# A change to a kernel

A Trainium2 kernel in raw Bass. Each change is traced through the code before it is run; then its result is given, and at the end why.

## The inputs

The reference program's inputs, by name, type and shape:

~~~text
dense_ctx: float32 [2048, 16]
ids: int32 [2048, 50]
tbl_0: float32 [125000, 16]
tbl_1: float32 [1000, 16]
tbl_2: float32 [125000, 16]
tbl_3: float32 [1000, 16]
tbl_4: float32 [125000, 16]
tbl_5: float32 [1000, 16]
tbl_6: float32 [1000, 16]
tbl_7: float32 [1000, 16]
tbl_8: float32 [1250, 16]
tbl_9: float32 [125000, 16]
tbl_10: float32 [125000, 16]
tbl_11: float32 [1250, 16]
tbl_12: float32 [12500, 16]
tbl_13: float32 [125000, 16]
tbl_14: float32 [1000, 16]
tbl_15: float32 [125000, 16]
tbl_16: float32 [1250, 16]
tbl_17: float32 [1000, 16]
tbl_18: float32 [125000, 16]
tbl_19: float32 [1250, 16]
tbl_20: float32 [1000, 16]
tbl_21: float32 [125000, 16]
tbl_22: float32 [1000, 16]
tbl_23: float32 [1250, 16]
tbl_24: float32 [125000, 16]
tbl_25: float32 [1250, 16]
tbl_26: float32 [12500, 16]
tbl_27: float32 [12500, 16]
tbl_28: float32 [12500, 16]
tbl_29: float32 [1000, 16]
tbl_30: float32 [1250, 16]
tbl_31: float32 [125000, 16]
tbl_32: float32 [125000, 16]
tbl_33: float32 [1000, 16]
tbl_34: float32 [12500, 16]
tbl_35: float32 [1250, 16]
tbl_36: float32 [1000, 16]
tbl_37: float32 [1250, 16]
tbl_38: float32 [1000, 16]
tbl_39: float32 [125000, 16]
tbl_40: float32 [1000, 16]
tbl_41: float32 [125000, 16]
tbl_42: float32 [1250, 16]
tbl_43: float32 [1250, 16]
tbl_44: float32 [1000, 16]
tbl_45: float32 [12500, 16]
tbl_46: float32 [12500, 16]
tbl_47: float32 [1250, 16]
tbl_48: float32 [1000, 16]
tbl_49: float32 [1250, 16]
W_top1: float32 [1241, 512]
b_top1: float32 [512]
W_top2: float32 [512, 256]
b_top2: float32 [256]
W_top3: float32 [256, 1]
~~~

## The kernel

This version passes the check below. Parts that the changes do not touch are left out, as marked.

~~~python
from contextlib import ExitStack
import numpy as np
import concourse.bass as bass
from concourse import mybir
F32 = mybir.dt.float32
F16 = mybir.dt.float16
I32 = mybir.dt.int32
U32 = mybir.dt.uint32
ALU = mybir.AluOpType
ACT = mybir.ActivationFunctionType
B = 2048
DIM = 16
NF = 50
ND = 16
TILE = 128
TPC = 4
CHUNK = TILE * TPC
NCH = B // CHUNK
NTILES = B // TILE
Q = 4
SPQ = TILE // Q
TWO = 2
STEP = 64
COLS = TILE // TWO
EVACS = 4
SLOTS = SPQ // TWO // EVACS
SCALE = 16.0
ROWS = [125000, 1000, 125000, 1000, 125000, 1000, 1000, 1000, 1250, 125000, 125000, 1250, 12500,
# ... lines 29 to 31 left out
SMALL_SIZES = (1000, 1250)
MED_SIZE = 12500
SMALL = [f for size in SMALL_SIZES for f in range(NF) if ROWS[f] == size]
NM = 2
MED = [f for f in range(NF) if ROWS[f] == MED_SIZE][:NM]
REST = [f for f in range(NF) if f not in SMALL and f not in MED]
BIG = MED + REST
NS, NB, NR = len(SMALL), len(BIG), len(REST)
GRP = 4
EVEN = NS - NS % GRP
FIELD = SMALL[:EVEN] + MED + SMALL[EVEN:] + REST
TP = 125
KS = [ROWS[f] // TP for f in SMALL]
KOFF = [sum(KS[:j]) for j in range(NS)]
KSUM = sum(KS)
KMAX = max(KS)
KM = MED_SIZE // TP
PR = 2
PRM = 4
MGRP = 2
NG = -(-NS // GRP)
NGM = NM // MGRP
TABLES = [range(q * GRP, min(NS, (q + 1) * GRP)) for q in range(NG)] + \
         [range(q * MGRP, (q + 1) * MGRP) for q in range(NGM)]
SLICES = [KS[q * GRP] // PR for q in range(NG)] + [KM // PRM] * NGM
SOFF = [sum(SLICES[:q]) for q in range(NG + NGM + 1)]
RING = 6
IDS_BUFS = 4
PICK_LAG = 6
assert all(KS[j] == PR * SLICES[j // GRP] for j in range(NS)) and len(MED) == NM
WSCALE = 64.0
ZSCALE = 16.0
JJ = NF // 2
JS = EVEN // 2
JM = NM // 2
WORDS = 2 * DIM
PICK_BITS = NS + 2 * NM
MED_HALF = MED_SIZE // PRM // 2
ST = 11
TOP = 5
PIECES = []
# ... lines 73 to 77 left out
TOP_P = _p
for _g in range(5):
    PIECES.append((ST * _g + 1, TOP, ST * _g, TOP, TOP_P + TOP * (_g // 2), TOP * (_g % 2)))
DENSE_P = TOP_P + 3 * TOP
DENSE_R = 2
DENSE_K = ND // DENSE_R
KP = DENSE_P + DENSE_R
NCOL = NF - 1
HID1, HID2 = 512, 256
N1, N2 = HID1 // 128, HID2 // 128
PLOADS = 4
PB = [sum(KS[:min(NS, i * GRP * NG // PLOADS)]) for i in range(PLOADS + 1)]
def groups_of(n):
    return range(NG if n == 0 else NG + NGM)
def slices_in(n):
    return SOFF[len(groups_of(n))]
FIRST_SLICE = [sum(slices_in(m) for m in range(n)) for n in range(NCH + 1)]
FIRST_GROUP = [sum(len(groups_of(m)) for m in range(n)) for n in range(NCH + 1)]
ORDER = [(n, q) for n in range(NCH) for q in groups_of(n)]
MORE = slices_in(1)
SLOT_AT = [-(-MORE * t // TPC) for t in range(TPC + 1)]
GROUP_POS = 8
EARLY = 11
MIDDLE = 13
def slice_of(s):
    q = next(q for q in range(NG + NGM) if s < SOFF[q + 1])
    return q, s - SOFF[q]
def slices_at(t, g):
    lo, hi = SLOT_AT[t], SLOT_AT[t + 1]
    return range(lo + (hi - lo) * g // GROUP_POS, lo + (hi - lo) * (g + 1) // GROUP_POS)
def end_of(o):
    n, q = ORDER[o]
    return FIRST_SLICE[n] + SOFF[q + 1]
def half_slot_of_end(o):
    n, q = ORDER[o]
    if n == 0:
        return 0
    at = SOFF[q + 1] - 1
    t = next(t for t in range(TPC) if at < SLOT_AT[t + 1])
    late = 2 * (at - SLOT_AT[t]) >= SLOT_AT[t + 1] - SLOT_AT[t]
    return 2 * ((n - 1) * TPC + t) + late
LOADS_FIRST = FIRST_GROUP[1] + IDS_BUFS
LOADS_AT = [[o for o in range(LOADS_FIRST, len(ORDER)) if half_slot_of_end(o - IDS_BUFS) == h]
            for h in range(2 * NTILES)]
IDS_COLS = NCH * NS * CHUNK // 128
IDSM_ROWS = (NCH - 1) * NM
IDSM_COLS = IDSM_ROWS * CHUNK // 128
MOVES = ((0, 1), (2, 3), (4, 5), (6, 7), (8,), (), (), ())
PIECE_INC = 16 * TWO * len(PIECES)
BIG_PIECES, CORNERS = PIECES[:6], PIECES[6:]
LAST_KS = (slice(0, 6), slice(6, ST))
FEED = 5
TURN_STEP, L2_STEP = 5, 7
L1_MM = ST * 3
ONE_K = ST - 1
LAG = 3
AHEAD = 8
PACE = 3
def fields_gathered(T):
    return range(0 if T < TPC else NM, NB)
def rows_gathered(T):
    return 16 * (NB + (T // TPC) * NR)
def build(nc, small, med, big, ids_small, ids_med, ids_sample, ids_big, dense, w1, w2, b2, w3, y):
    ctx = ExitStack()
    with ctx:
        def sb(name, shape, dt):
            return ctx.enter_context(nc.sbuf_tensor(name, shape, dt))
        def sem(name):
            return ctx.enter_context(nc.semaphore(name))
        ids16_dram = nc.dram_tensor("ids16_dram", (NCH * NS, CHUNK), F16).ap()
        ids16m_dram = nc.dram_tensor("ids16m_dram", (IDSM_ROWS, CHUNK), F16).ap()
        parts = sb("parts", [128, KSUM, 2, DIM], F16)
        parts_med = sb("parts_med", [128, NM, KM * 2 * DIM], F16)
        w1_sb = sb("w1_sb", [128, ST, 2, HID1], F16)
        w2_sb = sb("w2_sb", [128, N1, HID2], F32)
        w3_sb = sb("w3_sb", [128, HID2], F32)
        b2_sb = sb("b2_sb", [128, HID2], F32)
        identity = sb("identity", [128, 128], F32)
# ... lines 156 to 162 left out
        gidx = sb("gidx", [128, NTILES, NB], I32)
        emb = sb("emb", [128, TPC, NB, DIM], F32)
        split = sb("split", [128, TPC, JJ, 3, DIM, 2], F16)
        turned = sb("turned", [128, 2, SPQ, STEP], F16)
        turned2 = sb("turned2", [128, 2, SPQ, NF], F16)
# ... lines 168 to 170 left out
        z_parts = z_both[:, 1, :].bitcast(F16).rearrange("p (i s k b) -> p i s k b", i=2, s=2, b=TILE)
        h1 = sb("h1", [128, HID1], F32)
        h1_turned = sb("h1_turned", [128, N1, TILE], F32)
# ... lines 174 to 179 left out
        small_f32 = stage[:, 0:KSUM * DIM].rearrange("p (k d) -> p k d", d=DIM)
        def staged(after, cols):
            return (stage[:, after:after + cols].bitcast(I32), stage[:, after + cols:after + 2 * cols].bitcast(I32),
                    stage[:, after + 2 * cols:after + 2 * cols + cols // 2].bitcast(F16))
# ... lines 184 to 186 left out
        def med_parts(m):
            return parts_med[:, m, :].rearrange("p (k s d) -> p k s d", s=2, d=DIM)
        gram_ps = ctx.enter_context(nc.psum_tensor("gram_ps", [128, Q, 512], F32))
        look_ps = ctx.enter_context(nc.psum_tensor("look_ps", [128, 2, 512], F32))
        start_banks = (look_ps, gram_ps[:, 0:2, :])
        hid_ps = ctx.enter_context(nc.psum_tensor("hid_ps", [128, HID1], F32))
        mid_ps = ctx.enter_context(nc.psum_tensor("mid_ps", [128, N1, TILE], F32))
        out_ps = mid_ps[:, 0:N2, :].rearrange("p n b -> p (n b)")
        ids_in = sem("ids_in")
        sample_in = sem("sample_in")
        small_in = [sem(f"small_in{i}") for i in range(PLOADS)]
        med_in = [sem(f"med_in{i}") for i in range(NM)]
        pairs_made = sem("pairs_made")
        ids_cast = sem("ids_cast")
# ... lines 201 to 210 left out
        gathered = [sem(f"gathered{t}") for t in range(TPC)]
# ... lines 212 to 220 left out
        dve_step = sem("dve_step")
        turned_ready = sem("turned_ready")
        gram_done = sem("gram_done")
        gram_copied = sem("gram_copied")
# ... lines 225 to 227 left out
        z_hi = sem("z_hi")
        z_split = sem("z_split")
        packed = [sem(f"packed{h}") for h in range(2)]
        packs_begun = sem("packs_begun")
        dense_in = [sem(f"dense_in{i}") for i in range(2)]
        mlp_done = sem("mlp_done")
        mlp_copied = sem("mlp_copied")
        offsets_made = sem("offsets_made")
        identity_made = sem("identity_made")
        biased = sem("biased")
        scored = sem("scored")
        corners_in = sem("corners_in")
        y_turned = sem("y_turned")
        y_copied = sem("y_copied")
        y_out = sem("y_out")
        def piece_of(piece, T, a):
            r0, nr, c0, ncol, p0, k0 = piece
            return (z[p0:p0 + nr, T % 2, a, k0:k0 + ncol, :].rearrange("p k b -> p (k b)"),
                    gram[a * STEP + r0:a * STEP + r0 + nr, T % 2, c0 * COLS:(c0 + ncol) * COLS])
        def products(T):
            return z[0:KP, T % 2, :, :, :].rearrange("p a k b -> p k a b")
        def halves(T, x):
            return z_parts[0:KP, T % 2, x, :, :].rearrange("p k (a b) -> p k a b", a=TWO)
        def evacuation(T, e, a):
            at = slice(a * STEP, a * STEP + NF)
            n = COLS // EVACS
            src = gram_ps[at, :, 0:SLOTS * TWO * NF].rearrange("p k (b a j) -> p a j k b", a=TWO, j=NF)
            out = gram[at, T % 2, :].rearrange("p (j b) -> p j b", b=COLS)[:, :, e * n:(e + 1) * n]\
                .rearrange("p j (k b) -> p j k b", k=Q)
            return out, src[:, a, 0:NCOL]
        block = ctx.enter_context(nc.Block())
        @block.sync
        def _(sp):
            def load_ids_bc(o):
                n, q = ORDER[o]
                cnt = len(TABLES[q])
                if q < NG:
# ... lines 265 to 268 left out
                if o >= IDS_BUFS:
                    sp.wait_ge(onehot_ready, end_of(o - IDS_BUFS))
                sp.dma_start(ids_bc[:, o % IDS_BUFS, 0:cnt, :], src.unsqueeze(0).broadcast_to([128, cnt, CHUNK]))\
                  .then_inc(ids_bc_in[o % IDS_BUFS], 16)
            def load_sample_ids(n):
                if n > 0:
                    sp.wait_ge(picked, FIRST_GROUP[n])
                sp.dma_start(odd[:, :, :], ids_sample[n, :, :, :]).then_inc(sample_in, 16)
            def pack(T, sides=range(TWO), pieces=PIECES):
                if T >= 2:
                    sp.wait_ge(z_split, T - 1)
                sp.sem_inc(packs_begun, 1)
                sp.dma_start(z[DENSE_P:KP, T % 2, :, 0:DENSE_K, :].rearrange("p a k b -> p a (k b)"),
                             dense[:, T, :, :]).then_inc(dense_in[T % 2], 16)
                sp.wait_ge(gram_copied, TWO * EVACS * (T + 1))
                for a in sides:
                    for piece in pieces:
                        out, src = piece_of(piece, T, a)
                        sp.dma_start(out, src).then_inc(packed[T % 2], 16)
            sp.dma_start(ids_i32, ids_small).then_inc(ids_in, 16)
            sp.dma_start(idm_i32, ids_med).then_inc(ids_in, 16)
            sp.dma_start(small_f32[:, 0:PB[1], :], small[:, 0:PB[1], :]).then_inc(small_in[0], 16)
            sp.wait_ge(ids_cast, 1)
            sp.dma_start(ids16_dram.rearrange("r s -> (r s)").rearrange("(p n) -> p n", p=128), ids16).then_inc(ids_saved, 16)
            sp.wait_ge(ids_saved, 16)
            for q in range(IDS_BUFS):
                load_ids_bc(q)
# ... lines 296 to 324 left out
        def _(pool):
            def pace(T, f):
                fields = fields_gathered(T)
                if T < LAG:
                    i = T * NB + f
                    if i > AHEAD and f % PACE == 0:
                        pool.wait_ge(onehot_used, i - AHEAD)
                    return
                for e in range(EVACS):
                    if f == fields[e * len(fields) // EVACS] and EVACS * (T - LAG) + e > 0:
                        pool.wait_ge(gram_done, EVACS * (T - LAG) + e)
            def gathers(T):
                if T >= TPC:
                    pool.wait_ge(emb_read, T + 1 - TPC)
                for f in fields_gathered(T):
                    pace(T, f)
                    pool.indirect_dma_start(
                        emb[:, T % TPC, f, :], None, big[f],
                        bass.IndirectOffsetOnAxis(ap=gidx[:, T, f:f + 1], axis=0)).then_inc(gathered[T % TPC], 16)
            for s in range(len(SMALL_SIZES)):
                k = SMALL_SIZES[s] // TP // PR
                nc.gpsimd.iota(rows[0:TP, s, 0:k], [[1, k]], base=0, channel_multiplier=k,
                               allow_small_or_imprecise_dtypes=True)
            nc.gpsimd.iota(rows_med[0:TP, :], [[1, KM // PRM]], base=-MED_HALF, channel_multiplier=KM // PRM,
                           allow_small_or_imprecise_dtypes=True).then_inc(rows_made, 1)
            nc.gpsimd.iota(offsets[:, :], [[1, 128]], base=0, channel_multiplier=-1,
                           allow_small_or_imprecise_dtypes=True).then_inc(offsets_made, 1)
            pool.wait_ge(gidx_first, 16)
            gathers(0)
            pool.wait_ge(gidx_rest, 16)
            for T in range(1, NTILES):
                gathers(T)
            last = NTILES - 1
            pool.wait_ge(z_split, last - 1)
            pool.wait_ge(gram_copied, TWO * EVACS * NTILES)
            for a in range(TWO):
                for piece in CORNERS:
                    out, src = piece_of(piece, last, a)
                    pool.dma_start(out, src).then_inc(corners_in, 16)
        @block.vector
        def _(dve):
            def compare(n, q, k):
                o = FIRST_GROUP[n] + q
                s = FIRST_SLICE[n] + SOFF[q] + k
                if k == 0:
                    dve.wait_ge(ids_bc_in[o % IDS_BUFS], 16 * (o // IDS_BUFS + 1))
                if s >= RING:
                    dve.wait_ge(onehot_used, s - RING + 1)
                cnt = len(TABLES[q])
                if q < NG:
# ... lines 375 to 398 left out
                    def bit(at, width):
                        return odd[:, :, at:at + MGRP].rearrange("p t a -> p a t").unsqueeze(3)\
                            .broadcast_to([128, MGRP, TPC, width])
# ... lines 402 to 408 left out
            def find_odd(n):
                dve.wait_ge(sample_in, n * 16 + 16)
                nc.vector.tensor_scalar(odd[:, :, 0:NS + NM], odd[:, :, 0:NS + NM], 1, None, ALU.bitwise_and)
                nc.vector.tensor_scalar(odd[:, :, NS + NM:], odd[:, :, NS + NM:], 2, None, ALU.bitwise_and)\
                    .then_inc(odd_made, 1)
            def compare_and_pick(n, s):
                if s == RING:
                    find_odd(n)
                compare(n, *slice_of(s))
                for q in groups_of(n):
                    if s == SOFF[q + 1] + PICK_LAG:
                        pick(n, q)
            def last_picks(n):
                for q in groups_of(n):
                    if SOFF[q + 1] + PICK_LAG >= slices_in(n):
                        pick(n, q)
            def split_products(T):
                dve.wait_ge(z_hi, T + 1)
                for a in range(TWO):
                    last = nc.vector.scalar_tensor_tensor(halves(T, 1)[:, :, a, :], products(T)[:, :, a, :], ZSCALE,
                                                          halves(T, 0)[:, :, a, :], ALU.mult, ALU.subtract)
                last.then_inc(z_split, 1)
            def split_last(i):
                T, ks = NTILES - 1, LAST_KS[i]
                dve.wait_ge(z_hi, T + 1 + i)
                for a in range(TWO):
                    last = nc.vector.scalar_tensor_tensor(halves(T, 1)[:, ks, a, :], products(T)[:, ks, a, :], ZSCALE,
                                                          halves(T, 0)[:, ks, a, :], ALU.mult, ALU.subtract)
                last.then_inc(z_split, 1)
            def rows_by_parity(T):
                t = T % TPC
                runs = [(NM + 1 - a, NB, JS + JM + 1 - a, JJ, a) for a in range(2)]
                if T < TPC:
                    runs += [(a, NM, JS, JS + JM, a) for a in range(2)]
                return [(emb[:, t, f0:f1:2, :], split[:, t, j0:j1, 0, :, a], split[:, t, j0:j1, 1, :, a])
                        for f0, f1, j0, j1, a in runs]
            def split_rows(T):
                t = T % TPC
                dve.wait_ge(gathered[t], rows_gathered(T))
                for e, hi, lo in rows_by_parity(T):
                    last = nc.vector.tensor_scalar(hi, e, SCALE, None, ALU.mult)
                last.then_inc(dve_step, 1)
                dve.wait_ge(dve_step, 2 * T + 1)
                for e, hi, lo in rows_by_parity(T):
                    last = nc.vector.scalar_tensor_tensor(lo, e, SCALE, hi, ALU.mult, ALU.subtract)
                last.then_inc(emb_read, 1)
                known = JS + (JM if T >= TPC else 0)
                if t == 0:
                    dve.wait_ge(moved, FIRST_GROUP[T // TPC + 1])
                    nc.vector.tensor_copy(
                        split[:, :, 0:known, 2, :, :].rearrange("p t j d a -> p t j (d a)"),
                        split[:, :, 0:known, 0, :, :].rearrange("p t j d a -> p t j (d a)"))
                nc.vector.tensor_copy(
                    split[:, t, known:JJ, 2, :, :].rearrange("p j d a -> p j (d a)"),
                    split[:, t, known:JJ, 0, :, :].rearrange("p j d a -> p j (d a)")).then_inc(dve_step, 1)
            def turn(T):
                dve.wait_ge(dve_step, 2 * T + 2)
                if T >= 2:
                    dve.wait_ge(gram_done, EVACS * (T - 1))
                src = split[:, T % TPC, :, :, :, :].rearrange("p j s d a -> p j (s d a)").bitcast(U32)
                for buf, w0 in ((turned, 0), (turned2, DIM)):
                    out = buf[:, T % 2, :, 0:NF].bitcast(U32).rearrange("p b j -> p j b")
                    nc.vector.transpose(out, src[:, :, w0:w0 + WORDS]).then_inc(turned_ready, 1)
            def copy_dots(T, e):
                if e == 0:
                    dve.wait_ge(packed[T % 2], PIECE_INC * (T // 2))
                dve.wait_ge(gram_done, EVACS * T + e + 1)
                out, src = evacuation(T, e, 1)
                nc.vector.tensor_scalar(out, src, 1.0 / (SCALE * SCALE), None, ALU.mult).then_inc(gram_copied, 1)
            def med_low(i):
                dve.wait_ge(med_hi, i + 1)
                home = med_parts(i)
                nc.vector.scalar_tensor_tensor(home[0:TP, :, 1, :],
                                               med_f32[i][0:TP, :].rearrange("p (k d) -> p k d", d=DIM), SCALE,
                                               home[0:TP, :, 0, :], ALU.mult, ALU.subtract).then_inc(med_lo, 1)
            def slot(T):
                n = T // TPC + 1
                mine = range(SLOT_AT[T % TPC], SLOT_AT[T % TPC + 1])
                for s in mine[:EARLY]:
                    compare_and_pick(n, s)
                if T >= 4:
                    score(T - 4)
                split_rows(T)
                turn(T)
                for s in mine[EARLY:MIDDLE]:
                    compare_and_pick(n, s)
                if T >= 2:
                    split_products(T - 2)
                for s in mine[MIDDLE:]:
                    compare_and_pick(n, s)
                if T % TPC == TPC - 1:
                    last_picks(n)
            def score(T):
                dve.wait_ge(mlp_done, 3 * T + 3)
                nc.vector.tensor_tensor(h2[:, :], out_ps, b2_sb[:, :], ALU.add).then_inc(biased, 1)
                dve.wait_ge(biased, T + 1)
                nc.vector.scalar_tensor_tensor(h2[:, :], h2[:, :], 0.0, w3_sb[:, :], ALU.max, ALU.mult,
                                               accum_out=y_sb[:, T:T + 1]).then_inc(scored, 1)
            nc.vector.memset(turned[:, :, :, NF:], 0.0)
            dve.wait_ge(offsets_made, 1)
            nc.vector.tensor_scalar(identity[:, :], offsets[:, :], 0.0, None, ALU.is_equal).then_inc(identity_made, 1)
            dve.wait_ge(ids_in, 32)
            nc.vector.tensor_scalar(pair_i32, ids_i32, 1, None, ALU.logical_shift_right)
            nc.vector.tensor_scalar(quad_i32, idm_i32, 2, None, ALU.logical_shift_right).then_inc(pairs_made, 1)
            dve.wait_ge(pairs_made, 1)
            nc.vector.tensor_copy(ids16, pair_i32).then_inc(ids_cast, 1)
            nc.vector.tensor_scalar(idm16, quad_i32, -float(MED_HALF), None, ALU.add).then_inc(ids_cast, 1)
            dve.wait_ge(rows_made, 1)
            for s in range(slices_in(0)):
                i = SOFF.index(s) * PLOADS // NG if s in SOFF and SOFF.index(s) * PLOADS % NG == 0 else None
# ... lines 519 to 528 left out
            for T in range((NCH - 1) * TPC):
                slot(T)
                if T == 0:
                    dve.wait_ge(w1_hi, NG // 2)
                    nc.vector.scalar_tensor_tensor(w1_sb[0:KP, :, 1, :], w1_f32[0:KP], WSCALE, w1_sb[0:KP, :, 0, :],
                                                   ALU.mult, ALU.subtract).then_inc(w1_lo, 1)
                    dve.wait_ge(w1_lo, 1)
                    for a in range(TWO):
                        nc.vector.memset(z[96:128, :, a, TOP:ONE_K, :], 0.0)
                        last = nc.vector.memset(z[96:128, :, a, ONE_K, :], 1.0)
                    last.then_inc(w1_ready, 1)
            first = (NCH - 1) * TPC
            score(first - 4)
            for T in range(first, NTILES):
                split_products(T - 2)
                if T > first:
                    score(T - 3)
                split_rows(T)
                turn(T)
                if T == first:
                    score(T - 3)
                if T == NTILES - 1:
                    split_products(T - 1)
                for e in range(EVACS):
                    copy_dots(T, e)
            score(NTILES - 3)
            for i in range(len(LAST_KS)):
                split_last(i)
            score(NTILES - 2)
            score(NTILES - 1)
        @block.tensor
        def _(pe):
            def look_up(n, s, banks=(look_ps,)):
                q, k = slice_of(s)
                o = FIRST_GROUP[n] + q
                at_ring = (FIRST_SLICE[n] + s) % RING
                if k == 0 and o >= len(banks):
                    pe.wait_ge(looked_ready, o + 1 - len(banks))
                pe.wait_ge(onehot_ready, FIRST_SLICE[n] + s + 1)
                bank = banks[o % len(banks)]
                for i, j in enumerate(TABLES[q]):
                    if q < NG:
                        width = PR * WORDS
                        half, side = i // 2, i % 2
                        moving = parts[0:TP, KOFF[j] + PR * k:KOFF[j] + PR * (k + 1), :, :]
                    else:
                        width = PRM * WORDS
                        half, side = i, 0
                        moving = med_parts(j)[0:TP, PRM * k:PRM * (k + 1), :, :]
                    for t in range(TPC):
                        at = (t * 2 + side) * width if q < NG else t * width
                        last = nc.tensor.matmul(
                            bank[:, half, at:at + width], onehot[0:TP, at_ring, i, t * TILE:(t + 1) * TILE],
                            moving.rearrange("p i s d -> p (i s d)"), start=(k == 0 and side == 0 and t == 0),
                            stop=(k == SLICES[q] - 1), skip_group_check=True)
                last.then_inc(onehot_used, 1)
            def dots(T, e):
                if e == 0:
                    pe.wait_ge(turned_ready, 2 * T + 2)
                if EVACS * T + e > 0:
                    pe.wait_ge(gram_copied, TWO * (EVACS * T + e))
                for i in range(SLOTS):
                    b = TWO * (SLOTS * e + i)
                    for buf in (turned, turned2):
                        for r in range(Q):
                            p = slice(32 * r, 32 * r + 32)
                            last = nc.tensor.matmul(
                                gram_ps[:, r, i * TWO * NF:(i + 1) * TWO * NF],
                                turned[p, T % 2, b:b + TWO, :].rearrange("p a m -> p (a m)"),
                                buf[p, T % 2, b:b + TWO, 0:NF], start=(buf is turned), stop=(buf is turned2))
                last.then_inc(gram_done, 1)
            def first_layer(T, i):
                k, (w, x) = i // 3, ((0, 0), (1, 0), (0, 1))[i % 3]
                return nc.tensor.matmul(hid_ps[:, :], z_parts[0:KP, T % 2, x, k, :], w1_sb[0:KP, k, w, :],
                                        start=(i == 0), stop=(i == L1_MM - 1))
            def mlp(T, g):
                if g < FEED:
                    if g == 0:
                        pe.wait_ge(z_split, T + 1)
                        if T >= 1:
                            pe.wait_ge(mlp_copied, 2 * T - 1)
                    for i in range(g * L1_MM // FEED, (g + 1) * L1_MM // FEED):
                        if T == NTILES - 1 and i == 3 * LAST_KS[1].start:
                            pe.wait_ge(z_split, T + 2)
                        last = first_layer(T, i)
                    if g == FEED - 1:
                        last.then_inc(mlp_done, 1)
                elif g == TURN_STEP:
                    if T == 0:
                        pe.wait_ge(identity_made, 1)
                    else:
                        pe.wait_ge(scored, T)
                    pe.wait_ge(mlp_copied, 2 * T + 1)
                    for n in range(N1):
                        last = nc.tensor.transpose(mid_ps[:, n, :], h1[:, n * 128:(n + 1) * 128], identity[:, :])
                    last.then_inc(mlp_done, 1)
                elif g == L2_STEP:
                    pe.wait_ge(mlp_copied, 2 * T + 2)
                    for n in range(N1):
                        last = nc.tensor.matmul(out_ps, h1_turned[:, n, :], w2_sb[:, n, :],
                                                start=(n == 0), stop=(n == N1 - 1))
                    last.then_inc(mlp_done, 1)
            def slot(T):
                for g in range(GROUP_POS):
                    if T >= 1 and g % 2 == 0:
                        dots(T - 1, g // 2)
                    if T >= 3:
                        mlp(T - 3, g)
                    if T < (NCH - 1) * TPC:
                        for s in slices_at(T % TPC, g):
                            if s == SOFF[NG] and T < TPC:
                                pe.wait_ge(med_lo, NM)
                            look_up(T // TPC + 1, s)
            for s in range(slices_in(0)):
                if s in SOFF:
                    pe.wait_ge(parts_ready, SOFF.index(s) * PLOADS // NG + 1)
                look_up(0, s, banks=start_banks)
            for T in range((NCH - 1) * TPC + 1):
                if T == TPC - 1:
                    pe.wait_ge(weights_in, 16 * 4)
                    pe.wait_ge(w1_ready, 1)
                slot(T)
            first = (NCH - 1) * TPC
            for g in range(L2_STEP):
                mlp(first - 2, g)
            for T in range(first, NTILES - 1):
                for e in range(EVACS):
                    dots(T, e)
                    if e == 0:
                        mlp(T - 2, L2_STEP)
                for g in range(L2_STEP):
                    mlp(T - 1, g)
            last = NTILES - 1
            mlp(last - 2, L2_STEP)
            for e in range(EVACS):
                dots(last, e)
                if e in (1, 2):
                    mlp(last - 1, e - 1)
            for g in range(2, GROUP_POS):
                mlp(last - 1, g)
            for g in range(GROUP_POS):
                mlp(last, g)
            pe.wait_ge(scored, NTILES)
            nc.tensor.transpose(hid_ps[0:NTILES, 0:TILE], y_sb[:, :], identity[:, :]).then_inc(y_turned, 1)
        @block.scalar
        def _(act):
            def copy_dots(T, e):
                if e == 0 and T >= 2:
                    act.wait_ge(packed[T % 2], PIECE_INC * (T // 2))
                if e == 0 and T < 2:
                    act.wait_ge(med_lo, NM)
                act.wait_ge(gram_done, EVACS * T + e + 1)
                for a in range(TWO if T < (NCH - 1) * TPC else 1):
                    out, src = evacuation(T, e, a)
                    nc.scalar.activation(out, src, ACT.Copy, scale=1.0 / (SCALE * SCALE)).then_inc(gram_copied, 1)
            def copy_lookups(n, q, banks=(look_ps,)):
                o = FIRST_GROUP[n] + q
                if n > 0:
                    act.wait_ge(moved, FIRST_GROUP[n - 1] + min(q, len(groups_of(n - 1)) - 1) + 1)
                act.wait_ge(onehot_used, end_of(o))
                bank = banks[o % len(banks)]
                if q >= NG:
                    src = bank[:, :, :]
                    out = looked_med[:, q - NG, :, :, :, :].rearrange("p a t i w -> p a (t i w)")
                elif len(TABLES[q]) == GRP:
                    src = bank[:, :, :]
                    out = looked[:, q, :, :, :, :, :].rearrange("p h t a i w -> p h (t a i w)")
                else:
                    src = bank[:, 0, :].rearrange("p (t w) -> p t w", t=TPC)[:, :, 0:PR * WORDS]
                    out = looked[:, q, 0, :, 0, :, :].rearrange("p t i w -> p t (i w)")
                nc.scalar.activation(out, src, ACT.Copy).then_inc(looked_ready, 1)
            def move(n, q):
# ... lines 701 to 716 left out
                last.then_inc(moved, 1)
            def split_products(T):
                act.wait_ge(packed[T % 2], PIECE_INC * (T // 2 + 1))
                act.wait_ge(dense_in[T % 2], 16 * (T // 2 + 1))
                if T >= 2:
                    act.wait_ge(mlp_done, 3 * (T - 2) + 1)
                nc.scalar.activation(halves(T, 0), products(T), ACT.Copy, scale=ZSCALE).then_inc(z_hi, 1)
            def split_last(i):
                T, ks = NTILES - 1, LAST_KS[i]
                if i == 0:
                    act.wait_ge(packed[T % 2], PIECE_INC * (T // 2 + 1) - 16 * TWO * len(CORNERS))
                    act.wait_ge(corners_in, 16 * TWO * len(CORNERS))
                    act.wait_ge(dense_in[T % 2], 16 * (T // 2 + 1))
                    act.wait_ge(mlp_done, 3 * (T - 2) + 1)
                nc.scalar.activation(halves(T, 0)[:, ks], products(T)[:, ks], ACT.Copy, scale=ZSCALE).then_inc(z_hi, 1)
            def pack(T, pieces):
                act.wait_ge(z_split, T - 1)
                act.wait_ge(gram_copied, TWO * EVACS * (T + 1))
                for piece in pieces:
                    out, src = piece_of(piece, T, 1)
                    act.dma_start(out, src).then_inc(packed[T % 2], 16)
            def copy_mlp(T, g):
                if g == FEED - 1:
                    act.wait_ge(mlp_done, 3 * T + 1)
                    nc.scalar.activation(h1[:, :], hid_ps[:, :], ACT.Relu, scale=1.0 / (WSCALE * ZSCALE))\
                        .then_inc(mlp_copied, 1)
                elif g == TURN_STEP + 1:
                    act.wait_ge(mlp_done, 3 * T + 2)
                    nc.scalar.activation(h1_turned[:, :, :], mid_ps[:, :, :], ACT.Copy).then_inc(mlp_copied, 1)
            def med_high(i):
                act.wait_ge(med_in[i], 16)
                if i > 0:
                    act.wait_ge(med_lo, i)
                nc.scalar.activation(med_parts(i)[0:TP, :, 0, :],
                                     med_f32[i][0:TP, :].rearrange("p (k d) -> p k d", d=DIM), ACT.Copy,
                                     scale=SCALE).then_inc(med_hi, 1)
            def slot(T):
                n = T // TPC + 1
                for g in range(GROUP_POS):
                    if g % 2 == 1 and T >= 1:
                        copy_dots(T - 1, g // 2)
                    if T >= 3:
                        copy_mlp(T - 3, g)
                    if T >= TPC and T % TPC == 0:
                        for q in MOVES[g]:
                            move(T // TPC, q)
                    if n < NCH:
                        for s in slices_at(T % TPC, g):
                            q, k = slice_of(s)
                            if k == SLICES[q] - 1:
                                copy_lookups(n, q)
                    if g == 4 and T >= 2:
                        split_products(T - 2)
# ... lines 770 to 789 left out
            for i in range(NM):
                med_high(i)
            act.wait_ge(ids_saved, 32)
            for T in range((NCH - 1) * TPC + 1):
                slot(T)
            first = (NCH - 1) * TPC
            for g in range(L2_STEP):
                copy_mlp(first - 2, g)
            for T in range(first, NTILES):
                for e in range(EVACS):
                    copy_dots(T, e)
                if T < NTILES - 1:
                    split_products(T - 1)
                if T == NTILES - 2:
                    pack(T, PIECES)
                    split_products(T)
                if T == NTILES - 1:
                    pack(T, BIG_PIECES)
                for g in range(L2_STEP):
                    copy_mlp(T - 1, g)
            for i in range(len(LAST_KS)):
                split_last(i)
            for g in range(GROUP_POS):
                copy_mlp(NTILES - 1, g)
            act.wait_ge(y_turned, 1)
            nc.scalar.activation(y_row, hid_ps[0:NTILES, 0:TILE], ACT.Copy).then_inc(y_copied, 1)
            act.wait_ge(y_copied, 1)
            act.dma_start(y, y_row).then_inc(y_out, 16)
            act.wait_ge(y_out, 16)
def pair_rows():
# ... lines 820 to 835 left out
def kernel(**inputs):
# ... lines 837 to 869 left out
    ap = {k: nc.dram_tensor(k, v.shape, mybir.dt.from_np(v.dtype), kind="ExternalInput").ap()
          for k, v in arrays.items()}
    y = nc.dram_tensor("y", (NTILES, TILE), F32, kind="ExternalOutput").ap()
# ... lines 873 to 878 left out
~~~

## The check

Each version is built for the chip and then run in the instruction-level simulator with its race detector on. The run must end, and the outputs must be finite and agree with the reference within bounds. A version can fail by a data race, a semaphore race, a deadlock, NaN or inf, wrong values, a read of memory that it has not written, or a refusal by the build. The simulator fills memory that was never written with NaN and refuses most reads of bytes that still belong to an earlier tile.

## Change 1, to the kernel above

~~~diff
--- before.py
+++ after.py
@@ -125,7 +125,11 @@
 MOVES = ((0, 1), (2, 3), (4, 5), (6, 7), (8,), (), (), ())
 PIECE_INC = 16 * TWO * len(PIECES)
 BIG_PIECES, CORNERS = PIECES[:6], PIECES[6:]
-LAST_KS = (slice(0, 6), slice(6, ST))
+LAST = NTILES - 1
+LAST_KS = (range(0, 6), range(6, ST))
+LAST_J = (JS + JM, JS + JM + 5, JJ)
+LAST_FIELDS = 2 * (LAST_J[1] - LAST_J[0]) - 1
+HALVES = 2 * EVACS
 FEED = 5
 TURN_STEP, L2_STEP = 5, 7
 L1_MM = ST * 3
@@ -236,6 +240,11 @@
         identity_made = sem("identity_made")
         biased = sem("biased")
         scored = sem("scored")
+        gathered_last = sem("gathered_last")
+        half_done = sem("half_done")
+        half_by_act = sem("half_by_act")
+        half_by_dve = sem("half_by_dve")
+        hid_by_dve = sem("hid_by_dve")
         corners_in = sem("corners_in")
         y_turned = sem("y_turned")
         y_copied = sem("y_copied")
@@ -255,6 +264,10 @@
             out = gram[at, T % 2, :].rearrange("p (j b) -> p j b", b=COLS)[:, :, e * n:(e + 1) * n]\
                 .rearrange("p j (k b) -> p j k b", k=Q)
             return out, src[:, a, 0:NCOL]
+        def half_evacuation(h, a):
+            out, src = evacuation(LAST, h // 2, a)
+            k = slice(Q // 2 * (h % 2), Q // 2 * (h % 2 + 1))
+            return out[:, :, k, :], src[:, :, k, :]
         block = ctx.enter_context(nc.Block())
         @block.sync
         def _(sp):
@@ -280,7 +293,11 @@
                 sp.sem_inc(packs_begun, 1)
                 sp.dma_start(z[DENSE_P:KP, T % 2, :, 0:DENSE_K, :].rearrange("p a k b -> p a (k b)"),
                              dense[:, T, :, :]).then_inc(dense_in[T % 2], 16)
-                sp.wait_ge(gram_copied, TWO * EVACS * (T + 1))
+                if T < LAST:
+                    sp.wait_ge(gram_copied, TWO * EVACS * (T + 1))
+                else:
+                    sp.wait_ge(half_by_act, HALVES)
+                    sp.wait_ge(half_by_dve, HALVES)
                 for a in sides:
                     for piece in pieces:
                         out, src = piece_of(piece, T, a)
@@ -336,11 +353,13 @@
             def gathers(T):
                 if T >= TPC:
                     pool.wait_ge(emb_read, T + 1 - TPC)
-                for f in fields_gathered(T):
+                fields = fields_gathered(T)
+                for f in fields:
+                    landed = gathered[T % TPC] if T < LAST or f < fields[LAST_FIELDS] else gathered_last
                     pace(T, f)
                     pool.indirect_dma_start(
                         emb[:, T % TPC, f, :], None, big[f],
-                        bass.IndirectOffsetOnAxis(ap=gidx[:, T, f:f + 1], axis=0)).then_inc(gathered[T % TPC], 16)
+                        bass.IndirectOffsetOnAxis(ap=gidx[:, T, f:f + 1], axis=0)).then_inc(landed, 16)
             for s in range(len(SMALL_SIZES)):
                 k = SMALL_SIZES[s] // TP // PR
                 nc.gpsimd.iota(rows[0:TP, s, 0:k], [[1, k]], base=0, channel_multiplier=k,
@@ -354,12 +373,12 @@
             pool.wait_ge(gidx_rest, 16)
             for T in range(1, NTILES):
                 gathers(T)
-            last = NTILES - 1
-            pool.wait_ge(z_split, last - 1)
-            pool.wait_ge(gram_copied, TWO * EVACS * NTILES)
+            pool.wait_ge(z_split, LAST - 1)
+            pool.wait_ge(half_by_act, HALVES)
+            pool.wait_ge(half_by_dve, HALVES)
             for a in range(TWO):
                 for piece in CORNERS:
-                    out, src = piece_of(piece, last, a)
+                    out, src = piece_of(piece, LAST, a)
                     pool.dma_start(out, src).then_inc(corners_in, 16)
         @block.vector
         def _(dve):
@@ -429,7 +448,7 @@
                                                           halves(T, 0)[:, :, a, :], ALU.mult, ALU.subtract)
                 last.then_inc(z_split, 1)
             def split_last(i):
-                T, ks = NTILES - 1, LAST_KS[i]
+                T, ks = LAST, slice(LAST_KS[i].start, LAST_KS[i].stop)
                 dve.wait_ge(z_hi, T + 1 + i)
                 for a in range(TWO):
                     last = nc.vector.scalar_tensor_tensor(halves(T, 1)[:, ks, a, :], products(T)[:, ks, a, :], ZSCALE,
@@ -469,6 +488,47 @@
                 for buf, w0 in ((turned, 0), (turned2, DIM)):
                     out = buf[:, T % 2, :, 0:NF].bitcast(U32).rearrange("p b j -> p j b")
                     nc.vector.transpose(out, src[:, :, w0:w0 + WORDS]).then_inc(turned_ready, 1)
+            def last_rows(x):
+                T, j0, j1 = LAST, LAST_J[x], LAST_J[x + 1]
+                t = T % TPC
+                if x == 0:
+                    dve.wait_ge(gathered[t], rows_gathered(T - TPC) + 16 * LAST_FIELDS)
+                else:
+                    dve.wait_ge(gathered_last, 16 * (NR - LAST_FIELDS))
+                runs = []
+                for a in range(2):
+                    first = max(j0, JS + JM + 1 - a)
+                    f0, f1 = (NM + 2 * (j - JS - JM) - 1 + a for j in (first, j1))
+                    runs.append((emb[:, t, f0:f1 - 1:2, :], split[:, t, first:j1, 0, :, a], split[:, t, first:j1, 1, :, a]))
+                for e, hi, lo in runs:
+                    last = nc.vector.tensor_scalar(hi, e, SCALE, None, ALU.mult)
+                last.then_inc(dve_step, 1)
+                dve.wait_ge(dve_step, 2 * (T + x) + 1)
+                for e, hi, lo in runs:
+                    nc.vector.scalar_tensor_tensor(lo, e, SCALE, hi, ALU.mult, ALU.subtract)
+                nc.vector.tensor_copy(
+                    split[:, t, j0:j1, 2, :, :].rearrange("p j d a -> p j (d a)"),
+                    split[:, t, j0:j1, 0, :, :].rearrange("p j d a -> p j (d a)")).then_inc(dve_step, 1)
+                dve.wait_ge(dve_step, 2 * (T + x) + 2)
+                if x == 0:
+                    dve.wait_ge(gram_done, EVACS * (T - 1))
+                    j0 = 0
+                src = split[:, t, j0:j1, :, :, :].rearrange("p j s d a -> p j (s d a)").bitcast(U32)
+                for buf, w0 in ((turned, 0), (turned2, DIM)):
+                    out = buf[:, T % 2, :, 2 * j0:2 * j1].bitcast(U32).rearrange("p b j -> p j b")
+                    nc.vector.transpose(out, src[:, :, w0:w0 + WORDS]).then_inc(turned_ready, 1)
+            def copy_half(h):
+                if h == 0:
+                    dve.wait_ge(packed[LAST % 2], PIECE_INC * (LAST // 2))
+                dve.wait_ge(half_done, h + 1)
+                out, src = half_evacuation(h, 1)
+                nc.vector.tensor_scalar(out, src, 1.0 / (SCALE * SCALE), None, ALU.mult).then_inc(half_by_dve, 1)
+            def relu(n0, out_ready):
+                cols = slice(n0 * 128, N1 * 128)
+                nc.vector.tensor_scalar(h1[:, cols], hid_ps[:, cols], 0.0, 1.0 / (WSCALE * ZSCALE), ALU.max, ALU.mult)\
+                    .then_inc(out_ready, 1)
+            def copy_turned(n0, out_ready):
+                nc.vector.tensor_copy(h1_turned[:, n0:, :], mid_ps[:, n0:, :]).then_inc(out_ready, 1)
             def copy_dots(T, e):
                 if e == 0:
                     dve.wait_ge(packed[T % 2], PIECE_INC * (T // 2))
@@ -499,7 +559,7 @@
                 if T % TPC == TPC - 1:
                     last_picks(n)
             def score(T):
-                dve.wait_ge(mlp_done, 3 * T + 3)
+                dve.wait_ge(mlp_done, 3 * T + (3 if T < LAST else 4))
                 nc.vector.tensor_tensor(h2[:, :], out_ps, b2_sb[:, :], ALU.add).then_inc(biased, 1)
                 dve.wait_ge(biased, T + 1)
                 nc.vector.scalar_tensor_tensor(h2[:, :], h2[:, :], 0.0, w3_sb[:, :], ALU.max, ALU.mult,
@@ -539,23 +599,34 @@
                     last.then_inc(w1_ready, 1)
             first = (NCH - 1) * TPC
             score(first - 4)
-            for T in range(first, NTILES):
-                split_products(T - 2)
-                if T > first:
-                    score(T - 3)
+            split_products(first - 2)
+            for T in range(first, LAST):
                 split_rows(T)
                 turn(T)
                 if T == first:
                     score(T - 3)
-                if T == NTILES - 1:
-                    split_products(T - 1)
                 for e in range(EVACS):
                     copy_dots(T, e)
-            score(NTILES - 3)
+                split_products(T - 1)
+                score(T - 2)
+            last_rows(0)
+            split_products(LAST - 1)
+            last_rows(1)
+            for h in range(HALVES):
+                copy_half(h)
+            dve.wait_ge(mlp_done, 3 * (LAST - 1) + 1)
+            relu(0, mlp_copied)
+            score(LAST - 2)
+            dve.wait_ge(mlp_done, 3 * (LAST - 1) + 2)
+            copy_turned(0, mlp_copied)
             for i in range(len(LAST_KS)):
                 split_last(i)
-            score(NTILES - 2)
-            score(NTILES - 1)
+            score(LAST - 1)
+            dve.wait_ge(mlp_done, 3 * LAST + 1)
+            relu(N1 // 2, hid_by_dve)
+            dve.wait_ge(mlp_done, 3 * LAST + 3)
+            copy_turned(N1 // 2, hid_by_dve)
+            score(LAST)
         @block.tensor
         def _(pe):
             def look_up(n, s, banks=(look_ps,)):
@@ -597,6 +668,54 @@
                                 turned[p, T % 2, b:b + TWO, :].rearrange("p a m -> p (a m)"),
                                 buf[p, T % 2, b:b + TWO, 0:NF], start=(buf is turned), stop=(buf is turned2))
                 last.then_inc(gram_done, 1)
+            def half_dots(h):
+                if h == 0:
+                    pe.wait_ge(turned_ready, 2 * LAST + 4)
+                    pe.wait_ge(gram_copied, TWO * EVACS * LAST)
+                elif h >= 2:
+                    pe.wait_ge(half_by_act, h - 1)
+                    pe.wait_ge(half_by_dve, h - 1)
+                for i in range(SLOTS):
+                    b = TWO * (SLOTS * (h // 2) + i)
+                    for buf in (turned, turned2):
+                        for r in range(Q // 2 * (h % 2), Q // 2 * (h % 2 + 1)):
+                            p = slice(32 * r, 32 * r + 32)
+                            last = nc.tensor.matmul(
+                                gram_ps[:, r, i * TWO * NF:(i + 1) * TWO * NF],
+                                turned[p, LAST % 2, b:b + TWO, :].rearrange("p a m -> p (a m)"),
+                                buf[p, LAST % 2, b:b + TWO, 0:NF], start=(buf is turned), stop=(buf is turned2))
+                last.then_inc(half_done, 1)
+            def last_mlp():
+                T = LAST
+                pe.wait_ge(mlp_copied, 2 * T - 1)
+                for i, ks in enumerate(LAST_KS):
+                    pe.wait_ge(z_hi, T + 1 + i)
+                    for k in ks:
+                        for w in range(2):
+                            nc.tensor.matmul(hid_ps[:, :], z_parts[0:KP, T % 2, 0, k, :], w1_sb[0:KP, k, w, :],
+                                             start=(k == 0 and w == 0), stop=False)
+                    pe.wait_ge(z_split, T + 1 + i)
+                    for k in ks:
+                        last = nc.tensor.matmul(hid_ps[:, :], z_parts[0:KP, T % 2, 1, k, :], w1_sb[0:KP, k, 0, :],
+                                                start=False, stop=(k == ST - 1))
+                last.then_inc(mlp_done, 1)
+                pe.wait_ge(scored, T)
+                for n in range(N1):
+                    if n == 0:
+                        pe.wait_ge(mlp_copied, 2 * T + 1)
+                    if n == N1 // 2:
+                        pe.wait_ge(hid_by_dve, 1)
+                    turn = nc.tensor.transpose(mid_ps[:, n, :], h1[:, n * 128:(n + 1) * 128], identity[:, :])
+                    if n % 2 == 1:
+                        turn.then_inc(mlp_done, 1)
+                for n in range(N1):
+                    if n == 0:
+                        pe.wait_ge(mlp_copied, 2 * T + 2)
+                    if n == N1 // 2:
+                        pe.wait_ge(hid_by_dve, 2)
+                    last = nc.tensor.matmul(out_ps, h1_turned[:, n, :], w2_sb[:, n, :],
+                                            start=(n == 0), stop=(n == N1 - 1))
+                last.then_inc(mlp_done, 1)
             def first_layer(T, i):
                 k, (w, x) = i // 3, ((0, 0), (1, 0), (0, 1))[i % 3]
                 return nc.tensor.matmul(hid_ps[:, :], z_parts[0:KP, T % 2, x, k, :], w1_sb[0:KP, k, w, :],
@@ -608,8 +727,6 @@
                         if T >= 1:
                             pe.wait_ge(mlp_copied, 2 * T - 1)
                     for i in range(g * L1_MM // FEED, (g + 1) * L1_MM // FEED):
-                        if T == NTILES - 1 and i == 3 * LAST_KS[1].start:
-                            pe.wait_ge(z_split, T + 2)
                         last = first_layer(T, i)
                     if g == FEED - 1:
                         last.then_inc(mlp_done, 1)
@@ -649,25 +766,31 @@
                     pe.wait_ge(w1_ready, 1)
                 slot(T)
             first = (NCH - 1) * TPC
-            for g in range(L2_STEP):
+            for e in range(EVACS):
+                dots(first, e)
+                mlp(first - 2, e)
+            for g in range(EVACS, GROUP_POS):
                 mlp(first - 2, g)
-            for T in range(first, NTILES - 1):
-                for e in range(EVACS):
-                    dots(T, e)
-                    if e == 0:
-                        mlp(T - 2, L2_STEP)
+            for T in range(first, LAST):
+                if T > first:
+                    for e in range(EVACS):
+                        dots(T, e)
                 for g in range(L2_STEP):
                     mlp(T - 1, g)
-            last = NTILES - 1
-            mlp(last - 2, L2_STEP)
-            for e in range(EVACS):
-                dots(last, e)
-                if e in (1, 2):
-                    mlp(last - 1, e - 1)
-            for g in range(2, GROUP_POS):
-                mlp(last - 1, g)
-            for g in range(GROUP_POS):
-                mlp(last, g)
+                if T < LAST - 1:
+                    mlp(T - 1, L2_STEP)
+            mlp(LAST - 1, 0)
+            mlp(LAST - 2, L2_STEP)
+            mlp(LAST - 1, 1)
+            done = 2 * L1_MM // FEED
+            for h in range(HALVES):
+                half_dots(h)
+                for i in range(done + (L1_MM - done) * h // HALVES, done + (L1_MM - done) * (h + 1) // HALVES):
+                    last = first_layer(LAST - 1, i)
+            last.then_inc(mlp_done, 1)
+            for g in range(FEED, GROUP_POS):
+                mlp(LAST - 1, g)
+            last_mlp()
             pe.wait_ge(scored, NTILES)
             nc.tensor.transpose(hid_ps[0:NTILES, 0:TILE], y_sb[:, :], identity[:, :]).then_inc(y_turned, 1)
         @block.scalar
@@ -681,6 +804,19 @@
                 for a in range(TWO if T < (NCH - 1) * TPC else 1):
                     out, src = evacuation(T, e, a)
                     nc.scalar.activation(out, src, ACT.Copy, scale=1.0 / (SCALE * SCALE)).then_inc(gram_copied, 1)
+            def copy_half(h):
+                if h == 0:
+                    act.wait_ge(packed[LAST % 2], PIECE_INC * (LAST // 2))
+                act.wait_ge(half_done, h + 1)
+                out, src = half_evacuation(h, 0)
+                nc.scalar.activation(out, src, ACT.Copy, scale=1.0 / (SCALE * SCALE)).then_inc(half_by_act, 1)
+            def last_mlp():
+                cols, ns = slice(0, HID1 // 2), slice(0, N1 // 2)
+                act.wait_ge(mlp_done, 3 * LAST + 1)
+                nc.scalar.activation(h1[:, cols], hid_ps[:, cols], ACT.Relu, scale=1.0 / (WSCALE * ZSCALE))\
+                    .then_inc(mlp_copied, 1)
+                act.wait_ge(mlp_done, 3 * LAST + 2)
+                nc.scalar.activation(h1_turned[:, ns, :], mid_ps[:, ns, :], ACT.Copy).then_inc(mlp_copied, 1)
             def copy_lookups(n, q, banks=(look_ps,)):
                 o = FIRST_GROUP[n] + q
                 if n > 0:
@@ -722,7 +858,7 @@
                     act.wait_ge(mlp_done, 3 * (T - 2) + 1)
                 nc.scalar.activation(halves(T, 0), products(T), ACT.Copy, scale=ZSCALE).then_inc(z_hi, 1)
             def split_last(i):
-                T, ks = NTILES - 1, LAST_KS[i]
+                T, ks = LAST, slice(LAST_KS[i].start, LAST_KS[i].stop)
                 if i == 0:
                     act.wait_ge(packed[T % 2], PIECE_INC * (T // 2 + 1) - 16 * TWO * len(CORNERS))
                     act.wait_ge(corners_in, 16 * TWO * len(CORNERS))
@@ -731,7 +867,11 @@
                 nc.scalar.activation(halves(T, 0)[:, ks], products(T)[:, ks], ACT.Copy, scale=ZSCALE).then_inc(z_hi, 1)
             def pack(T, pieces):
                 act.wait_ge(z_split, T - 1)
-                act.wait_ge(gram_copied, TWO * EVACS * (T + 1))
+                if T < LAST:
+                    act.wait_ge(gram_copied, TWO * EVACS * (T + 1))
+                else:
+                    act.wait_ge(half_by_act, HALVES)
+                    act.wait_ge(half_by_dve, HALVES)
                 for piece in pieces:
                     out, src = piece_of(piece, T, 1)
                     act.dma_start(out, src).then_inc(packed[T % 2], 16)
@@ -793,24 +933,26 @@
             for T in range((NCH - 1) * TPC + 1):
                 slot(T)
             first = (NCH - 1) * TPC
-            for g in range(L2_STEP):
-                copy_mlp(first - 2, g)
-            for T in range(first, NTILES):
+            for T in range(first, LAST):
+                if T > first:
+                    split_products(T - 1)
                 for e in range(EVACS):
                     copy_dots(T, e)
-                if T < NTILES - 1:
+                if T == first:
+                    for g in range(L2_STEP):
+                        copy_mlp(T - 2, g)
                     split_products(T - 1)
-                if T == NTILES - 2:
+                if T == LAST - 1:
                     pack(T, PIECES)
                     split_products(T)
-                if T == NTILES - 1:
-                    pack(T, BIG_PIECES)
                 for g in range(L2_STEP):
                     copy_mlp(T - 1, g)
+            for h in range(HALVES):
+                copy_half(h)
+            pack(LAST, BIG_PIECES)
             for i in range(len(LAST_KS)):
                 split_last(i)
-            for g in range(GROUP_POS):
-                copy_mlp(NTILES - 1, g)
+            last_mlp()
             act.wait_ge(y_turned, 1)
             nc.scalar.activation(y_row, hid_ps[0:NTILES, 0:TILE], ACT.Copy).then_inc(y_copied, 1)
             act.wait_ge(y_copied, 1)
~~~

### Trace

1. The hunks in order.
 - Constants: `LAST`=15, `LAST_KS` becomes ranges, `LAST_J`, `LAST_FIELDS`, `HALVES`=8.
 - Five semaphores: `gathered_last`, `half_done`, `half_by_act`, `half_by_dve`, `hid_by_dve`.
 - `half_evacuation`: slices of `gram_ps` and `gram`.
 - sync `pack`: new waits for tile 15.
 - pool: tile 15 gathers signal two semaphores; the corner DMAs wait on the half counts.
 - vector: `last_rows`, `copy_half`, `relu`, `copy_turned`, `score` count, reordered tail; touches `split`, `turned`, `turned2`, `gram`, `h1`, `h1_turned`, `hid_ps`, `mid_ps`.
 - tensor: `half_dots`, `last_mlp`, reordered tail; touches `gram_ps`, `hid_ps`, `mid_ps`.
 - scalar: `copy_half`, `last_mlp`, pack waits, reordered tail.

2. Constants. `MOVES` names groups 0 to 8, so NG=8 and NGM=1; the branch for a short table that reads only `bank[:, 0, :]` without a side fits a remainder of one, giving NS=29, JS=14, JM=1, NR=19, NB=21. Then `LAST_J`=(15, 20, 25) and `LAST_FIELDS`=9.

3. Do the gathers of tile 15 match `last_rows`? Fields are 2..20, and `f < fields[9]` sends 2..10 to `gathered[3]`. Part 0 waits `rows_gathered(11)` + 144, which counts those nine.
 For x=0, a=0: first=16, f 3:10:2 is 3,5,7,9 for j 16..19. For a=1: first=15, f 2:11:2 is 2,4,6,8,10 for j 15..19. Part 1 gives 11..19 and 12..20, five each, for j 20..24, and waits 160, which is ten fields. Shapes and bytes agree.

4. Counters in `last_rows`. `dve_step` is 30 after tile 14. Part 0 takes it to 31 and 32, part 1 to 33 and 34, against waits `2 * (T + x) + 1` and `+ 2`: 31, 32, 33, 34. `turned_ready` goes from 30 to 34, and `half_dots(0)` waits `2 * LAST + 4` = 34.
 Does the transpose read `lo` too early? The tensor_copy that signals follows the `lo` instructions on VectorE, which the Trainium skill (the tensor engine page) calls strict FIFO, and its completion is waited for. The overwrite of `turned[:, 1]` waits `gram_done` 56, so all dots of tile 13 are over. Column offsets 0 and 40 of F16 stay on 4-byte boundaries for the U32 view. `emb_read` stops at 15 while its highest wait is 12.

5. Tail order, searched for a cycle. PE: dots(12) mixed with mlp(10), mlp(11) with its L2 step, dots(13), mlp(12), dots(14), mlp(13) up to step 6.
 At T=12, DVE does `split_products(11)` then `score(10)`, waiting `mlp_done` 33, which mlp(10,7) gives before mlp(11,5) asks `scored` 11. At T=13, ACT does `split_products(12)` first; it needs pack(12), which needs `gram_copied` 104, reached at T=12. At T=14, `score(12)` needs 39, given by mlp(12,7). ACT's `split_products(14)` needs pack(14), which needs `gram_copied` 120, and DVE has issued its share by then.
 DVE's `split_products(LAST - 1)` raises `z_split` to 15, which mlp(14,0) needs before `half_dots`. No cycle shows in the printed lines; the middle of sync is left out.

6. `half_dots`. Half h uses banks 0,1 when even and 2,3 when odd. h=0 waits `gram_copied` 120, which covers h=1 too. h=2 waits both half counters at 1; h=7 at 6. Bank pair reuse is therefore ordered. ACT reads rows 0..49 and DVE rows 64..113, so quadrants 0,1 against 2,3. While one pair is read, PE writes the other pair. This part keeps engines apart by bank and quadrant. `gram[:, 1]` reuse waits `packed[1]` at seven packs.
 `first_layer(14, i)`: `done`=13, then 13+20h//8 up to 33, so all 33 matmuls run and `mlp_done` becomes 43.

7. Tile 14 evacuated by DVE: wait 43, `relu(0, mlp_copied)` gives 29; `score(13)` has 42 already; wait 44, `copy_turned(0, mlp_copied)` gives 30. ACT's own counts ended at 28, which PE awaited in mlp(13,7) before 43 could arise, so the mixed increments are ordered. Relu as max with 0 then a positive multiply gives the same value. PSUM reads to SBUF are legal for VectorE.

8. `last_mlp` sums: each k gets (x=0,w=0), (x=0,w=1), (x=1,w=0), the same three products as `first_layer`. `z_hi` waits 16 and 17, `z_split` waits 16 and 17; both are reached by `split_last`. `mlp_done`: L1 gives 46, the transposes n=1 and n=3 give 47 and 48, L2 gives 49; ACT waits 46, 47; DVE waits 46, 48, 49. `mlp_copied` gives 31 and 32. The counts close.

9. What shares a bank in `last_mlp`? `hid_ps` is [128, 512] F32, 2048 bytes a partition: one bank. At `mlp_done` 46 ACT starts `hid_ps[:, cols]` with columns 0..255 and DVE starts `relu(N1 // 2, hid_by_dve)` with columns 256..511. Both wait on the same value and neither on the other, and both cover all 128 partitions. The columns are disjoint but the bank and the quadrants are the same. The Trainium skill (PSUM) says two engines in one bank and quadrant collide even for reads at disjoint columns.

10. Is `mid_ps` ordered better? It is [128, 4, 128] F32, 4·128·4 = 2048 bytes: one bank again. PE does transposes n=0,1, raising 47; ACT then runs `nc.scalar.activation(h1_turned[:, ns, :], mid_ps[:, ns, :], ACT.Copy)`. PE's next wait before n=2 is `pe.wait_ge(hid_by_dve, 1)`, which DVE's relu supplies and which does not depend on ACT's second copy. So PE writes `mid_ps[:, 2:4]` while ACT reads `mid_ps[:, 0:2]`: a TensorE write against a ScalarE read in the same bank and all quadrants, unordered.

11. A third place: L2 n=0 waits only `mlp_copied` 32 (ACT's half). `out_ps` is `mid_ps[:, 0:N2, :]`, and DVE's `copy_turned(N1 // 2, hid_by_dve)` of `mid_ps[:, 2:4]` may still be reading; the `hid_by_dve` 2 wait stands only before n=2. PE's write and DVE's read meet in one bank.
 Does an earlier wait cover it? The old code waited `mlp_copied` for a full copy of `mid_ps` before L2, and the full h1 before transposing; the new halves drop exactly those orders. Byte ranges stay disjoint.

12. Remaining places. The final transpose into `hid_ps` waits `scored` 16, after all readers of `hid_ps`. Pool and sync corner and piece DMAs wait both half counters at 8, and the z buffer through `z_split` 14. These close.

13. Weighing: counts, field maps and deadlock order hold. The finding is PSUM bank sharing by two engines with no order, in `hid_ps` (read with read) and in `mid_ps` (PE write with ACT or DVE read). The first is met as soon as `mlp_done` reaches 46. Since the disjoint bytes remain, the forecast depends on the race detector working by bank, which the list of failures suggests. The forecast is a failure by a PSUM bank conflict.

Verdict before the run: it fails with a data race (chance of passing: 27 in 100).

### Result

The version failed with a data race.

~~~text
PsumBankConflict: PSUM bank conflict (core 0): Activation READ(hid_ps) and the earlier DVE READ(hid_ps) both use PSUM bank 6, partitions 0-31, and nothing orders them: the earlier instruction is DVE instruction #536 and engine Activation is only synchronized with DVE instructions through #533.
Prior Instruction I-2530 : DVE TensorScalarPtr wait:S[mlp_done]>=46 out=[dt.float32@h1_set+256:[[512, 128], [1, 256]]] in=[dt.float32@hid_ps_set+256:[[512, 128], [1, 256]], 0, 0.0009765625] op0=AluOpType.max reverse0=False op1=AluOpType.mult reverse1=False apply_transpose=False is_tensor_scalar_addr=False is_scalar_tensor_tensor=False is_tensor_tensor_scan=False negate_second_output=False  update:S[hid_by_dve]++1
Current Instruction I-8906 : ACT Activation wait:S[mlp_done]>=46 out=[dt.float32@h1_set:[[512, 128], [1, 256]]] in=[dt.float32@hid_ps_set:[[512, 128], [1, 256]], 0, 0.0009765625, 0] func=ActivationFunctionType.Relu  update:S[mlp_copied]++1
~~~

## Trying a fix

Step 9 found it: the message pairs ACT I-8906 with DVE I-2530 on bank 6, both at `mlp_done` 46, with ACT synchronized only through DVE #533, short of #536. Steps 10 and 11 name the same slip in `mid_ps`. DVE's halves need idle banks: `gram_ps` 0 and 1.

~~~diff
--- before.py
+++ after.py
@@ -526,8 +526,12 @@
             def relu(n0, out_ready):
                 cols = slice(n0 * 128, N1 * 128)
-                nc.vector.tensor_scalar(h1[:, cols], hid_ps[:, cols], 0.0, 1.0 / (WSCALE * ZSCALE), ALU.max, ALU.mult)\
+                src = gram_ps[:, 0, cols] if n0 > 0 else hid_ps[:, cols]
+                nc.vector.tensor_scalar(h1[:, cols], src, 0.0, 1.0 / (WSCALE * ZSCALE), ALU.max, ALU.mult)\
                     .then_inc(out_ready, 1)
             def copy_turned(n0, out_ready):
-                nc.vector.tensor_copy(h1_turned[:, n0:, :], mid_ps[:, n0:, :]).then_inc(out_ready, 1)
+                src = mid_ps[:, :, :]
+                if n0 > 0:
+                    src = gram_ps[:, 1, n0 * TILE:N1 * TILE].rearrange("p (n b) -> p n b", b=TILE)
+                nc.vector.tensor_copy(h1_turned[:, n0:, :], src).then_inc(out_ready, 1)
             def copy_dots(T, e):
                 if e == 0:
@@ -688,4 +692,6 @@
             def last_mlp():
                 T = LAST
+                low, high = slice(0, HID1 // 2), slice(HID1 // 2, HID1)
+                sides = ((hid_ps[:, low], low), (gram_ps[:, 0, high], high))
                 pe.wait_ge(mlp_copied, 2 * T - 1)
                 for i, ks in enumerate(LAST_KS):
@@ -693,10 +699,12 @@
                     for k in ks:
                         for w in range(2):
-                            nc.tensor.matmul(hid_ps[:, :], z_parts[0:KP, T % 2, 0, k, :], w1_sb[0:KP, k, w, :],
-                                             start=(k == 0 and w == 0), stop=False)
+                            for out, cols in sides:
+                                nc.tensor.matmul(out, z_parts[0:KP, T % 2, 0, k, :], w1_sb[0:KP, k, w, cols],
+                                                 start=(k == 0 and w == 0), stop=False)
                     pe.wait_ge(z_split, T + 1 + i)
                     for k in ks:
-                        last = nc.tensor.matmul(hid_ps[:, :], z_parts[0:KP, T % 2, 1, k, :], w1_sb[0:KP, k, 0, :],
-                                                start=False, stop=(k == ST - 1))
+                        for out, cols in sides:
+                            last = nc.tensor.matmul(out, z_parts[0:KP, T % 2, 1, k, :], w1_sb[0:KP, k, 0, cols],
+                                                    start=False, stop=(k == ST - 1))
                 last.then_inc(mlp_done, 1)
                 pe.wait_ge(scored, T)
@@ -706,5 +714,6 @@
                     if n == N1 // 2:
                         pe.wait_ge(hid_by_dve, 1)
-                    turn = nc.tensor.transpose(mid_ps[:, n, :], h1[:, n * 128:(n + 1) * 128], identity[:, :])
+                    out = mid_ps[:, n, :] if n < N1 // 2 else gram_ps[:, 1, n * TILE:(n + 1) * TILE]
+                    turn = nc.tensor.transpose(out, h1[:, n * 128:(n + 1) * 128], identity[:, :])
                     if n % 2 == 1:
                         turn.then_inc(mlp_done, 1)
~~~

ACT and DVE now read different banks, and PE's remaining writes avoid both. Reusing `gram_ps` is ordered: PE's wait for `mlp_copied` 29 follows DVE's `copy_half(7)`, and `z_hi` 16 follows ACT's. Each column keeps its products and their order; semaphore counts do not change. No PSUM is added. The remaining risks are the accumulation-group check on the split matmuls and a fault later in the tail that this one hid, both smaller than the evidence for passing. Chance of passing: 86 in 100.

The patched version passed the check.

The run confirms that the patched version passes as a whole; it was not run on a chip. The patch cures the fault: in tile 15, VectorE reads banks 0 and 1 of `gram_ps` and both engines keep their halves. It gives up full-width products: PE issues 66 half-width matmuls instead of 33 in the first layer. No run tested the `mid_ps` hunks alone, so they are not proven separately. The try's sentence that "PE's remaining writes avoid both" is too wide: the second layer still writes `mid_ps` and the final transpose still writes `hid_ps`, both read by ScalarE, and PE's waits order those writes after the reads.

## Why change 1 failed

The Trainium skill (PSUM) states the rule by bank and 32-partition quadrant, reads against reads included; disjoint columns do not help. In the kernel before the change, `copy_mlp` on ScalarE read all of `hid_ps`, so one queue made every such read.

A chip would be harmed where the reads overlap, which the shared wait makes likely (not run): the skill page measures PSUM_COLLISION, status 1004 and wrong data for ScalarE-read with VectorE-read, disjoint columns included.

The trace in hindsight. The forecast was right, and step 9 decided it. Step 13's doubt, that the forecast "depends on the race detector working by bank", is settled: it does, and for two reads.

Step 2 inferred NS=29 from `MOVES` and the short-table branch, because part of `ROWS` is left out; the verdict does not rest on it.

Steps 10 and 11 named further conflicts in `mid_ps`; the failing run stopped before showing them. The patched version has neither: the transposes n=2,3 go to another bank, and the second layer's first write to `mid_ps` waits for ScalarE's copy, the last read of that bank before it.

To carry over. When a change splits the evacuation of a PSUM tensor between ScalarE and VectorE, check the bank and quadrants rather than the columns: two engines' accesses to one bank and quadrant with no order between them conflict even at disjoint columns and even when both only read.
